# A change to a kernel

A Trainium2 kernel in raw Bass. Each change is traced through the code before it is run; then its result is given, and at the end why.

## The inputs

From the reference program:

~~~python
kernel_name = 'mk_gnn_resnorm_d2_gnn_r8_756aa2'
~~~

The reference program's inputs, by name, type and shape:

~~~text
x: float32 [12500, 256]
src: int32 [212500]
dst: int32 [212500]
edge_attr_4: float32 [212500, 4]
edge_attr_8: float32 [212500, 8]
node_vec1: float32 [12500, 1]
L0_gnn_sc_w0: float32 [64, 64]
L0_gnn_sc_w1: float32 [64, 64]
L0_gnn_lin1_w0: float32 [64, 64]
L0_gnn_lin1_w1: float32 [64, 64]
L0_gnn_fc_w1: float32 [8, 64]
L0_gnn_fc_w2: float32 [64, 256]
L0_gnn_lin2_w00: float32 [64, 64]
L0_gnn_lin2_w01: float32 [64, 64]
L0_gnn_lin2_w10: float32 [64, 64]
L0_gnn_lin2_w11: float32 [64, 64]
L1_gnn_lin_w: float32 [256, 256]
L1_gnn_att: float32 [8, 64]
L1_gnn_ln_w: float32 [256]
L1_gnn_ln_b: float32 [256]
~~~

## The kernel

This version passes the check below. Parts that the changes do not touch are left out, as marked.

~~~python
import math
from contextlib import ExitStack
import concourse.bass as bass
from concourse import mybir
from concourse.alu_op_type import AluOpType as ALU
F32 = mybir.dt.float32
I32 = mybir.dt.int32
ACT = mybir.ActivationFunctionType
AX = mybir.AxisListType.X
P = 128
NODES = 12500
EDGES = 212500
FEAT = 256
MUL = 64
SCALARS = 8
HEADS = 8
HEAD_DIM = FEAT // HEADS
BATCH = 7
BATCHES = 2 * math.ceil(NODES / P / BATCH / 2)
NODE_TILES = BATCHES * BATCH
NODES_PAD = NODE_TILES * P
TILES = 14
HALF = TILES // 2
# ... lines 24 to 26 left out
PER_ROW = EDGES_PAD // P
WINDOW = 128
TABLE = NODES_PAD + WINDOW
ROUNDS = math.ceil(NODES_PAD / WINDOW)
ROUND_BLOCK = 14
# ... lines 32 to 37 stand in the diff
GROUP_SUBS = 4
SUB_TILES = GROUP_SUBS * RUN
SUB_GROUPS = math.ceil(EDGES / (GROUP_SUBS * SUB))
SUBS = SUB_GROUPS * GROUP_SUBS
SUM_WIDE = 10 * MUL
# ... lines 43 to 48 left out
NEG_SLOPE = 0.2
C_S = math.sin(math.pi / 8.0)
C_X = math.cos(math.pi / 8.0)
CONV_SCALE = C_X / math.sqrt(20.0) / math.sqrt(2 * MUL)
SELF_SCALE = C_S / math.sqrt(MUL)
# ... lines 54 to 59 stand in the diff
def in_turns(eng, steps, turn, body, peeled=1):
# ... lines 61 to 66 stand in the diff
def is_pair(i, n):
    return type(i) is int and i == n
def wait_alone(eng, sem, value):
    eng.wait_ge(sem, value)
    eng.nop(nofuse=True)
class Phase:
# ... lines 73 to 77 left out
    def __exit__(self, *e):
        if e[0] is None:
            self.clear()
        return self.stack.__exit__(*e)
    def sb(self, name, shape, dt=F32):
        return self.stack.enter_context(self.nc.sbuf_tensor(f"{self.name}_{name}", shape, dt))
    def ps(self, name, shape, dt=F32):
        return self.stack.enter_context(self.nc.psum_tensor(f"{self.name}_{name}", shape, dt))
    def sem(self, name):
        s = self.stack.enter_context(self.nc.semaphore(f"{self.name}_{name}"))
        self.sems.append(s)
        return s
# ... lines 90 to 94 left out
def constants(nc, io, c):
    with Phase(nc, "const") as ph:
        loaded, ramped, zeroed, made = ph.sem("loaded"), ph.sem("ramped"), ph.sem("zeroed"), ph.sem("made")
        ones = ph.sb("ones", [P, P])
        with nc.Block() as block:
            @block.sync
            def _(sp):
                sp.dma_start(c["factor"][:], io["node_factor"]).then_inc(loaded, 16)
                for name in ("first_dst", "last_dst", "sub_first", "sub_last"):
# ... lines 104 to 115 left out
            def _(dve):
# ... lines 117 to 120 left out
                nc.vector.memset(c["sub_first"][:, 0:1], 0).then_inc(made, 1)
                dve.wait_ge(made, 4)
                for to, last, first in (("reach", "last_dst", "first_dst"), ("sub_reach", "sub_last", "sub_first")):
                    nc.vector.tensor_tensor(c[to][:], c[last][:], c[first][:], ALU.subtract).then_inc(made, 1)
                for to, of in (("step", "first_dst"), ("sub_step", "sub_first")):
                    nc.vector.tensor_tensor(c[to][:], c[of][:, 1:], c[of][:, 0:-1], ALU.subtract).then_inc(made, 1)
                nc.vector.tensor_copy(c["sub_start_f"][:], c["sub_first"][:]).then_inc(made, 1)
# ... lines 128 to 147 left out
def project_sources(nc, io, c, y):
    with Phase(nc, "lin1") as ph:
# ... lines 150 to 158 left out
        with nc.Block() as block:
            @block.sync
            def _(sp):
                def load(s, b):
                    sp.dma_start(xt[:, b].rearrange("p c j n -> p c (j n)"),
                                 xt_dram[:, :, bass.ds(s * BATCH * P, BATCH * P)]).then_inc(x_in[b], 16)
# ... lines 165 to 270 left out
def convolve_edges(nc, io, c, y, sums):
    with Phase(nc, "conv") as ph:
        fc1 = ph.sb("fc1", [P, P])
        fc2 = ph.sb("fc2", [P, 2, 4 * MUL])
        es = ph.sb("es", [P, 2, HALF * P])
        ids = ph.sb("ids", [P, 2, 2 * TILES], I32)
        ea = ph.sb("ea", [P, 2, TILES * 4])
        ht = ph.sb("ht", [P, 2, HALF, P])
        xg = ph.sb("xg", [P, 2, TILES, FEAT])
# ... lines 280 to 285 left out
        agg_s = ph.sb("agg_s", [P, 2, 8 * MUL])
# ... lines 287 to 310 left out
        with Phase(nc, "conv_r") as rs:
            place = place_windows(nc, c, rs, psum_a[0])
            meta_in = [rs.sem(f"meta_in{b}") for b in range(2)]
            rows_in = [[rs.sem(f"rows_in{b}_{k}") for k in range(TILES)] for b in range(2)]
# ... lines 315 to 317 left out
            ad_done, mids_done, agg_done = rs.sem("ad_done"), rs.sem("mids_done"), rs.sem("agg_done")
            copied, added = rs.sem("agg_copied"), rs.sem("added")
            def one_round():
                place()
                with nc.Block() as block:
# ... lines 323 to 340 left out
                    def _(pool):
                        def add_sums(g, b, first):
# ... lines 343 to 345 left out
                            at = pool.value_load(c["start_i"][0:1, bass.ds(g, 1)], min_val=0, max_val=NODES_PAD)
# ... lines 347 to 366 left out
                        for b in range(2):
                            for k in range(TILES):
                                pool.wait_ge(rows_in[b][k], 16 * GROUPS // 2)
                    @block.tensor
                    def _(pe):
                        def hidden(g, b, i, first):
                            pe.wait_ge(meta_in[b], 48 * (i + 1))
# ... lines 374 to 380 left out
                        def weigh(g, b, k, t, first):
                            pe.wait_ge(silu_done, g + 1)
                            if not first:
                                pe.wait_ge(mids_done, t - BANKS + 1)
                            nc.tensor.matmul(psum_w[(TILES * b + k) % BANKS][:, 0:4].rearrange("p q f -> p (q f)"),
                                             ht[:, b, k % HALF], fc2[:, k // HALF], start=True, stop=True,
                                             skip_group_check=True).then_inc(w_done, 1)
                        def pair(i, first, last):
# ... lines 389 to 392 left out
                            for b in range(2):
                                g = 2 * i + b
                                last_g = last and b == 1
                                for k in range(TILES):
# ... lines 397 to 408 left out
                                    pe.wait_ge(mids_done, t + 1)
                                    pe.wait_ge(ad_done, t + 1)
                                    nc.tensor.matmul(psum_a[b][:], sel[:, b, k],
                                                     mids[:, k % HALF].rearrange("p q f -> p (q f)"),
                                                     start=(k == 0), stop=(k == TILES - 1)).then_inc(agg_done, 1)
                        in_pairs(pe, GROUPS, pair)
                    @block.scalar
                    def _(act):
                        def silu(g, b, first):
                            act.wait_ge(h_done, g + 1)
                            if not first:
                                act.wait_ge(w_done, TILES * (g - 1))
                            flat = ht[:, b].rearrange("f k p -> f (k p)")
                            half = HALF * P // 2
                            for q in range(2):
                                a = nc.scalar.activation(flat[:, q * half:(q + 1) * half], psum_h[q][:, 0:half],
                                                         ACT.Silu, scale=1.0 / math.sqrt(SCALARS))
                            a.then_inc(silu_done, 1)
                        def copy_out(g, b, first):
                            act.wait_ge(agg_done, TILES * (g + 1))
                            if not first:
                                act.wait_ge(added, 16 * (g - 1))
                            nc.scalar.activation(agg_s[:, b], psum_a[b][:], ACT.Copy).then_inc(copied, 1)
                        def pair(i, first, last):
                            if first:
                                silu(0, 0, True)
                            for b in range(2):
                                g = 2 * i + b
                                for k in range(TILES):
# ... lines 438 to 443 left out
                                    nc.scalar.activation(mids[:, s, 0:4], raw[:, s, 0:4], ACT.Copy,
                                                         scale=ea[:, b, 4 * k:4 * k + 1]).then_inc(ad_done, 1)
# ... lines 446 to 449 left out
                    def _(dve):
                        def select(g, b, i, half, first):
                            if half == 0:
                                dve.wait_ge(meta_in[b], 48 * (i + 1))
# ... lines 454 to 457 left out
                                if not first:
                                    dve.wait_ge(agg_done, TILES * (g - 1))
# ... lines 460 to 464 left out
                        def dot_products(g, b, i, half):
                            n = 2 * g + half
                            for k in range(half * HALF, (half + 1) * HALF):
                                dve.wait_ge(rows_in[b][k], 16 * (i + 1))
                            shape = [P, HALF, 3, MUL]
                            part = slice(half * HALF, (half + 1) * HALF)
                            e = ea[:, b].rearrange("p (k f) -> p k f", f=4)[:, part, 1:4]
                            nc.vector.tensor_tensor(
                                dots[:], xg[:, b, part, MUL:].rearrange("p k (c f) -> p k c f", c=3),
# ... lines 474 to 480 left out
                        def pair(i, first, last):
# ... lines 482 to 485 left out
                            for b in range(2):
                                g = 2 * i + b
                                last_g = last and b == 1
                                for k in range(TILES):
# ... lines 490 to 492 left out
                                    if not (first and b == 0 and k < HALF):
                                        dve.wait_ge(agg_done, t - HALF + 1)
                                    w = psum_w[(TILES * b + k) % BANKS]
                                    m, x = mids[:, s], xg[:, b, k].rearrange("p (c f) -> p c f", c=4)
# ... lines 497 to 505 left out
                                    nc.vector.tensor_tensor(
                                        m[:, 4:7], raw[:, s, 4:5].to_broadcast([P, 3, MUL]),
                                        ea[:, b, 4 * k + 1:4 * k + 4].unsqueeze(2).to_broadcast([P, 3, MUL]),
                                        ALU.mult).then_inc(mids_done, 1)
                                    if k == 4:
                                        dot_products(g, b, i, 1)
                                    if k in (6, 8) and not last_g:
                                        select(g + 1, 1 - b, i + b, (k - 6) // 2, first and b == 0)
                                    if k == 11 and not last_g:
                                        dot_products(g + 1, 1 - b, i + b, 0)
                        in_pairs(dve, GROUPS, pair)
# ... lines 517 to 523 stand in the diff
    DEPTH = 8
# ... lines 525 to 535 stand in the diff
        agg_s = ph.sb("agg_s", [P, GROUP_SUBS, 4 * MUL])
        row_no = ph.sb("row_no", [P, 1])
        hand = ph.sb("hand", [P, SUBS])
# ... lines 539 to 545 stand in the diff
        psum_a = [ph.ps(f"a{b}", [P, 512]) for b in range(2)]
        psum_own = ph.ps("dve", [P, 512])
        ramp = psum_own[:, 0:ROWS]
# ... lines 549 to 563 stand in the diff
                for m in range(4):
                    nc.gpsimd.iota(row_no[ROWS * m:ROWS * (m + 1)], [[0, 1]], base=0, channel_multiplier=1,
                                   allow_small_or_imprecise_dtypes=True).then_inc(numbered, 1)
            @block.vector
            def _(dve):
                nc.vector.memset(fc1[:], 0.0).then_inc(zeroed, 1)
                nc.vector.memset(es[:], 0.0).then_inc(zeroed, 1)
# ... lines 571 to 575 left out
                nc.vector.tensor_copy(ramp, c["ramp"][:, 0:ROWS]).then_inc(set_up, 1)
                dve.wait_ge(set_up, 3)
                for m in range(4):
                    nc.vector.memset(mask[ROWS * m:ROWS * (m + 1), m:m + 1], 1.0).then_inc(set_up, 1)
# ... lines 580 to 603 left out
            def _(sp):
# ... lines 605 to 613 left out
                sp.dma_start(sums[NODES:NODES_PAD + ROWS, :], zeros[0:NODES_PAD + ROWS - NODES, :])\
                    .then_inc(cleared, 16)
                sp.wait_ge(cleared, 16)
                sp.wait_ge(weights_in, 16 * 8)
        with nc.Block() as block:
            @block.sync
# ... lines 620 to 626 stand in the diff
                                 io["sub_attr"][bass.ds(g, 1)].rearrange("o p k -> (o p) k")).then_inc(meta_in[b], 16)
                    sp.dma_start(es[0:2 * SCALARS, b], io["sub_scalars_t"][:, bass.ds(g * PAIRS * P, PAIRS * P)])\
                        .then_inc(meta_in[b], 16)
# ... lines 630 to 674 stand in the diff
                    if q == 0:
                        pe.wait_ge(meta_in[b], 48 * (i + 1))
                    if not (first and q == 0):
                        pe.wait_ge(silu_done, 2 * g + q)
                    part = slice(q * HALF_PAIRS * P, (q + 1) * HALF_PAIRS * P)
                    nc.tensor.matmul(psum_h[:, 0:HALF_PAIRS * P], fc1[:], es[:, b, part], start=True,
                                     stop=True).then_inc(h_done, 1)
                def weigh(g, b, u, early):
                    n = PAIRS * g + u
                    if u % HALF_PAIRS == 0:
                        pe.wait_ge(silu_done, 2 * g + 1 + u // HALF_PAIRS)
                    if not early:
                        pe.wait_ge(mids_done, 2 * n - 2)
                    for h in range(2):
                        part = slice(h * MUL, (h + 1) * MUL)
                        mm = nc.tensor.matmul(psum_w[:, 2 * (u % 2) + h, 0:4 * MUL], ht[part, b % 2, u], fc2[part],
                                              start=True, stop=True, skip_group_check=True)
                    mm.then_inc(w_done, 1)
                def add_up(g, b, i, k):
                    s, j = k // RUN, k % RUN
                    t = SUB_TILES * g + k
                    a = psum_a[s % 2]
                    x = mids[:, (SUB_TILES * b + k) % DEPTH]
                    if j == 0 and not (not has(i, b, -1) and s < 2):
                        pe.wait_ge(copied, GROUP_SUBS * g + s - 1)
                    pe.wait_ge(sel_done, t + 1)
                    pe.wait_ge(mids_done, t + 1)
                    for m in range(4):
                        w, of = (4 * MUL, x[:, 0:4]) if m == 0 else (2 * MUL, x[:, 3 + m::4 - m])
                        mm = nc.tensor.matmul(a[ROWS * m:ROWS * (m + 1), 0:w].rearrange("p (q f) -> p q f", f=MUL),
                                              sel[:, b % 2, k, m], of, start=(j == 0), stop=False,
                                              skip_group_check=True)
                    mm.then_inc(agg_done, 1)
                def hand_on(g, b, i, s):
                    if s > 0 or has(i, b, -1):
                        if s == 0:
                            pe.wait_ge(hand_done, g + 1)
                        pe.wait_ge(copied, GROUP_SUBS * g + s)
                        for m in range(4):
                            w = 4 * MUL if m == 0 else 2 * MUL
                            mm = nc.tensor.matmul(psum_a[s % 2][ROWS * m:ROWS * m + 1, 0:w], hand_col[:, b, s, m:m + 1],
                                                  agg_s[:, (s - 1) % GROUP_SUBS, 0:w], start=False, stop=True,
                                                  skip_group_check=True)
                        mm.then_inc(summed, 1)
                    else:
                        pe.wait_ge(hand_done, 1)
                        pe.wait_ge(agg_done, RUN)
                        pe.nop().then_inc(summed, 1)
                def turn(i):
                    if type(i) is int and i == 0:
# ... lines 725 to 747 stand in the diff
                def silu(g, b, q, early):
                    act.wait_ge(h_done, 2 * g + q + 1)
                    if q == 0 and not early:
                        act.wait_ge(w_done, PAIRS * (g - 1))
                    nc.scalar.activation(ht[:, b % 2, q * HALF_PAIRS:(q + 1) * HALF_PAIRS].rearrange("f u p -> f (u p)"),
                                         psum_h[:, 0:HALF_PAIRS * P], ACT.Silu, scale=1.0 / math.sqrt(SCALARS))\
                        .then_inc(silu_done, 1)
                def copy_out(g, s, early):
# ... lines 756 to 774 stand in the diff
            def _(dve):
                def place(g, b, i):
                    dve.wait_ge(meta_in[b], 48 * (i + 1))
                    shape = [P, GROUP_SUBS, RUN]
                    nc.vector.tensor_tensor(
# ... lines 780 to 785 stand in the diff
                        mask[:].unsqueeze(1).to_broadcast(shape), ALU.mult).then_inc(hand_done, 1)
                def select(g, b, k, early):
                    if k == 0:
                        dve.wait_ge(rel_done, g + 1)
                    if not early:
                        dve.wait_ge(agg_done, SUB_TILES * (g - 2) + k + 1)
                    shape = [P, 4, ROWS]
                    nc.vector.scalar_tensor_tensor(
                        out=sel[:, b % 2, k], in0=ramp.unsqueeze(1).to_broadcast(shape), scalar=rel[:, b % 2, k:k + 1],
                        in1=ea[:, b, k].unsqueeze(2).to_broadcast(shape), op0=ALU.is_equal,
                        op1=ALU.mult).then_inc(sel_done, 1)
                def products(g, b, i, u):
                    n, t, d = PAIRS * g + u, SUB_TILES * g + 2 * u, (SUB_TILES * b + 2 * u) % DEPTH
                    dve.wait_ge(w_done, n + 1)
                    if has(i, b, -1) or 2 * u >= DEPTH:
                        dve.wait_ge(agg_done, t + 2 - DEPTH)
                    for k in (2 * u, 2 * u + 1):
                        dve.wait_ge(rows_in[b][k], 16 * (i + 1))
                    w = psum_w[:, 2 * (u % 2):2 * (u % 2) + 2, 0:4 * MUL].rearrange("p h (q f) -> p h q f", f=MUL)
                    nc.vector.tensor_tensor(
                        mids[:, d:d + 2, 0::7], w[:, :, 0:2],
                        xg[:, b, 2 * u:2 * u + 2, 0:MUL].unsqueeze(2).to_broadcast([P, 2, 2, MUL]), ALU.mult)
                    shape = [P, 2, 3, MUL]
                    for h in range(2):
                        nc.vector.tensor_tensor(
                            mids[:, d + h, 1:7].rearrange("p (q c) f -> p q c f", q=2),
                            w[:, h, 2:4].unsqueeze(2).to_broadcast(shape),
                            xg[:, b, 2 * u + h, MUL:].rearrange("p (c f) -> p c f", c=3).unsqueeze(1)
                            .to_broadcast(shape), ALU.mult).then_inc(mids_done, 1)
# ... lines 815 to 832 stand in the diff
                in_subs(dve, turn)
def end_convolution(nc, io, c, sums, x1, xpa, att, chunks):
    TURN = 2 * BATCH - 1
    PAIR = 2 * BATCH
    with Phase(nc, f"mid{chunks}") as ph:
# ... lines 838 to 840 left out
        lin2 = ph.sb("lin2", [P, 6, P])
# ... lines 842 to 847 left out
        rows = ph.sb("rows", [P, 2, BATCH, chunks, P])
        rows_t = ph.sb("rows_t", [P, 2, chunks, P])
# ... lines 850 to 858 left out
        buffers = 2 if chunks == 4 else 1
# ... lines 860 to 865 left out
        stored = [ph.sem(f"stored{b}") for b in range(2)]
# ... lines 867 to 873 left out
        with nc.Block() as block:
            @block.sync
            def _(sp):
# ... lines 877 to 883 left out
                third = (0, 1, w10) if chunks == 4 else (0, 0, w01)
                fourth = (1, 0, w10) if chunks == 4 else (1, 1, w10)
# ... lines 886 to 888 left out
                block_matrix(sp, w_in, lin2_raw[:, 3 if chunks == 4 else 2, :], [fourth])
                block_matrix(sp, w_in, lin2_raw[:, 4, :], [(1, 0, w01)])
                block_matrix(sp, w_in, lin2_raw[:, 5, :], [(0, 1, w10)])
                sp.dma_start(att[NODES_PAD:TABLE, :], att_zero[:]).then_inc(att_out, 16)
                with nc.allow_non_contiguous_dma(reason="columns of the attention's block matrix, once"):
                    for h in range(HEADS):
                        at = h * HEAD_DIM % P
# ... lines 896 to 901 left out
            def _(dve):
# ... lines 903 to 908 left out
                nc.vector.tensor_scalar(lin2[:], lin2_raw[:], CONV_SCALE, None, ALU.mult).then_inc(w_made, 1)
# ... lines 910 to 927 left out
        with nc.Block() as block:
            @block.sync
            def _(sp):
                def load(s, b):
                    sp.dma_start(rows[:, b].rearrange("p j q f -> p (j q f)"), batch_rows(sums, s))\
                        .then_inc(x_in[b], 16)
                    sp.dma_start(xt[:, b].rearrange("p c j n -> p c (j n)"),
                                 xt_dram[:, :, bass.ds(s * BATCH * P, BATCH * P)]).then_inc(x_in[b], 16)
                    sp.dma_start(xn[:, b].rearrange("p j f -> p (j f)"), batch_rows(io["x"], s)).then_inc(x_in[b], 16)
# ... lines 937 to 942 left out
                def pair(i, first, last):
                    if first:
                        load(0, 0)
                        load(1, 1)
                    for b in range(2):
                        s = 2 * i + b
                        if not last:
                            wait_alone(sp, pre_done, BATCH * (s + 1))
                            load(s + 2, b)
                        wait_alone(sp, out_done, BATCH * (s + 1))
                        sp.dma_start(batch_rows(x1, s), out[:, b].rearrange("p j f -> p (j f)")).then_inc(stored[b], 16)
# ... lines 954 to 958 left out
                for b in range(2):
                    sp.wait_ge(stored[b], 16 * BATCHES // 2)
                    sp.wait_ge(proj_stored[b], 32 * BATCHES // 2)
            @block.tensor
            def _(pe):
                def pair(i, first, last):
                    def step(t, n, exists):
                        if exists(0):
# ... lines 967 to 971 left out
                            for q in range(chunks):
                                mm = nc.tensor.transpose(psum_s[n % buffers][:, q], rows[:, b, j, q], c["ident"][:])
                            mm.then_inc(s_turned, 1)
                        if exists(1):
# ... lines 976 to 980 left out
                            z = psum_z[r]
                            if chunks == 4:
                                for q in (2, 3):
                                    nc.tensor.matmul(z[:, 0:FEAT], rows_t[:, r, q],
# ... lines 985 to 995 stand in the diff
                                mm = nc.tensor.matmul(z[:, h * P:(h + 1) * P], xt[:, b, h, j], w_self[:, h],
                                                      start=False, stop=True, skip_group_check=True)
                            mm.then_inc(z_done, 1)
                        if exists(TURN):
# ... lines 1000 to 1020 left out
            def _(act):
                def pair(i, first, last):
                    def step(t, n, exists):
                        if exists(0):
# ... lines 1025 to 1027 left out
                            nc.scalar.activation(rows_t[:, n % 2], psum_s[n % buffers][:, 0:chunks], ACT.Copy).then_inc(s_copied, 1)
# ... lines 1029 to 1052 left out
            def _(dve):
                def pair(i, first, last):
                    def step(t, n, exists):
# ... lines 1056 to 1076 left out
                        if n % BATCH == 4 and exists(BATCH + 4):
# ... lines 1078 to 1081 left out
                            if exists(BATCH + 4 + PAIR):
                                dve.wait_ge(stored[b], 16 * (i + (n - BATCH) // PAIR))
# ... lines 1084 to 1090 left out
def source_maxima(nc, io, c, att, scores):
    with Phase(nc, "maxima") as ph:
# ... lines 1093 to 1116 left out
        rows_in = [[ph.sem(f"rows_in{b}_{k}") for k in range(TILES)] for b in range(2)]
# ... lines 1118 to 1228 left out
def attend_edges(nc, io, c, xpa, att, scores, sums):
    with Phase(nc, "att") as ph:
        ids = ph.sb("ids", [P, 2, 2 * TILES], I32)
        sc = ph.sb("sc", [P, 2, TILES, 2, HEADS])
        ai = ph.sb("ai", [WINDOW, 2, HEADS])
        xg = ph.sb("xg", [P, 2, TILES, FEAT + HEADS])
        agg_s = ph.sb("agg_s", [P, 2, FEAT + HEADS])
# ... lines 1236 to 1244 left out
        meta_in = [ph.sem(f"meta_in{b}") for b in range(2)]
        rows_in = [[ph.sem(f"rows_in{b}_{k}") for k in range(TILES)] for b in range(2)]
# ... lines 1247 to 1249 left out
        msg_done, agg_done = ph.sem("msg_done"), ph.sem("agg_done")
        copied, added = ph.sem("agg_copied"), ph.sem("added")
        place = place_windows(nc, c, ph, psum_a[0])
        def one_round():
            place()
            with nc.Block() as block:
                @block.sync
                def _(sp):
                    def pair(i, first, last):
                        for b in range(2):
# ... lines 1260 to 1267 left out
                            at = sp.value_load(c["start_i"][0:1, bass.ds(g, 1)], min_val=0, max_val=NODES_PAD)
# ... lines 1269 to 1271 left out
                def _(pool):
                    def add_sums(g, b, first):
# ... lines 1274 to 1276 left out
                        at = pool.value_load(c["start_i"][0:1, bass.ds(g, 1)], min_val=0, max_val=NODES_PAD)
# ... lines 1278 to 1421 left out
def attend_in_order(nc, io, c, xpa, att, sums):
    LINE = TILES + 2
    WIDE = FEAT + HEADS
    QUARTS = math.ceil(TILES / 4)
    PARTS = ((0, 4), (4, 8), (8, 11), (11, 14))
    with Phase(nc, "ord") as ph:
        ids = ph.sb("ids", [P, TURN, 2 * TILES], I32)
        near = ph.sb("near", [P, TURN, 2, TILES], I32)
        ai = ph.sb("ai", [WINDOW, TURN, HEADS])
        xg = ph.sb("xg", [P, TURN, TILES, WIDE])
        agg_s = ph.sb("agg_s", [P, 2, WIDE])
# ... lines 1433 to 1438 left out
        hand_col = ph.sb("hand_col", [P, TURN])
# ... lines 1440 to 1465 left out
        meta_in = [ph.sem(f"meta_in{b}") for b in range(TURN)]
        rows_in = [[ph.sem(f"rows_in{b}_{k}") for k in range(TILES)] for b in range(TURN)]
# ... lines 1468 to 1478 left out
        msg_done, agg_done, summed = ph.sem("msg_done"), ph.sem("agg_done"), ph.sem("summed")
        copied, stored = ph.sem("agg_copied"), ph.sem("stored")
# ... lines 1481 to 1486 left out
        def has(i, b, d):
            return type(i) is not int or 0 <= TURN * i + b + d < ATT_GROUPS
# ... lines 1489 to 1521 left out
        with nc.Block() as block:
            @block.sync
            def _(sp):
                def load(g, b, first):
                    if not first:
                        wait_alone(sp, below_done, g - TURN + 1)
                    sp.dma_start(ids[:, b], io["ids"][bass.ds(g, 1)].rearrange("o p k -> (o p) k"))\
                        .then_inc(meta_in[b], 16)
                    sp.dma_start(near[:, b].rearrange("p d k -> p (d k)"),
                                 io["near"][bass.ds(g, 1)].rearrange("o p k -> (o p) k")).then_inc(meta_in[b], 16)
                    at = sp.value_load(c["start_i"][0:1, bass.ds(g, 1)], min_val=0, max_val=NODES_PAD)
                    sp.dma_start(ai[:, b], att[bass.ds(at, WINDOW), HEADS:2 * HEADS]).then_inc(meta_in[b], 16)
                def store(g, b, first):
                    wait_alone(sp, copied, g + 1)
                    if not first:
                        wait_alone(sp, stored, 16 * g)
                    at = sp.value_load(c["start_i"][0:1, bass.ds(g, 1)], min_val=0, max_val=NODES_PAD)
                    sp.dma_start(sums[bass.ds(at, WINDOW), :], agg_s[:, b % 2]).then_inc(stored, 16)
# ... lines 1540 to 1570 left out
            def _(pe):
# ... lines 1572 to 1605 left out
                def hand_on(g, b, second):
# ... lines 1607 to 1612 left out
                    nc.tensor.matmul(psum_hand[:, WIDE:WIDE + HEADS], c["ident"][:, P - 1:P],
                                     tops[:, (b - 1) % TURN, 1], start=True, stop=True,
                                     skip_group_check=True).then_inc(handed, 1)
                def add_up(g, b, i, k):
                    pe.wait_ge(msg_done, TILES * g + k + 1)
                    nc.tensor.matmul(psum_a[b % 2][:, 0:WIDE], sel[:, b, k], xg[:, b, k], start=(k == 0),
                                     stop=(k == TILES - 1 and not has(i, b, -1)),
                                     skip_group_check=True).then_inc(agg_done, 1)
                def turn(i):
# ... lines 1622 to 1628 left out
                    for b in range(TURN):
# ... lines 1630 to 1632 left out
                        more = has(i, b, 1)
                        after, after_i = (b + 1) % TURN, i + (b + 1) // TURN
# ... lines 1635 to 1649 left out
                        if has(i, b, -1):
                            pe.wait_ge(carry_done, g)
                            nc.tensor.matmul(psum_a[b % 2][:, 0:WIDE], first_row[:], carry[:], start=False, stop=True,
                                             skip_group_check=True).then_inc(summed, 1)
# ... lines 1654 to 1658 left out
            def _(act):
# ... lines 1660 to 1684 left out
                def turn(i):
# ... lines 1686 to 1690 left out
                    for b in range(TURN):
# ... lines 1692 to 1694 left out
                        more = has(i, b, 1)
# ... lines 1696 to 1802 left out
                def weigh(g, b, part):
                    if part == 0:
                        dve.wait_ge(prob_done, g + 1)
                    k0, k1 = PARTS[part]
                    x = xg[:, b, k0:k1, 0:FEAT].rearrange("p k (h d) -> p k h d", h=HEADS)
                    nc.vector.tensor_tensor(
                        x, x, prob[:, k0:k1].unsqueeze(3).to_broadcast([P, k1 - k0, HEADS, HEAD_DIM]),
                        ALU.mult).then_inc(msg_done, k1 - k0)
# ... lines 1811 to 1863 left out
        rows_in = [ph.sem(f"rows_in{b}") for b in range(2)]
        x_in = [ph.sem(f"x_in{b}") for b in range(2)]
        stored = [ph.sem(f"stored{b}") for b in range(2)]
# ... lines 1867 to 1877 left out
                def load(s, b):
                    sp.dma_start(rows[:, b].rearrange(flat), batch_rows(heads, s)).then_inc(rows_in[b], 16)
                    sp.dma_start(xn[:, b].rearrange(flat), batch_rows(x1, s)).then_inc(x_in[b], 16)
                def store(s, b):
                    wait_alone(sp, out_done, s + 1)
                    sp.dma_start(batch_rows(out_dram, s), res[:, b].rearrange(flat)).then_inc(stored[b], 16)
# ... lines 1884 to 1998 left out
    sums = scratch("sum_rows", [TABLE, 8 * MUL])
# ... lines 2000 to 2102 left out
~~~

## The check

Each version is built for the chip and then run in the instruction-level simulator with its race detector on. The run must end, and the outputs must be finite and agree with the reference within bounds. A version can fail by a data race, a semaphore race, a deadlock, NaN or inf, wrong values, a read of memory that it has not written, or a refusal by the build. The simulator fills memory that was never written with NaN and refuses most reads of bytes that still belong to an earlier tile.

## Change 1, to the kernel above

~~~diff
--- before.py
+++ after.py
@@ -32,6 +32,7 @@
 BANKS = 4
 AHEAD = 3
 TURN = 4
+SUB_TURN = 2
 RUN = 3
 SUB = RUN * P
 ROWS = 32
@@ -54,6 +55,7 @@
 def in_pairs(eng, steps, body, peeled=1):
     for i in range(peeled):
         body(i, i == 0, False)
+    eng.addr_align(256, max_nops=32)
     with eng.Fori(peeled, steps // 2 - 1) as i:
         body(i, False, False)
     body(steps // 2 - 1, False, True)
@@ -61,6 +63,7 @@
     last = math.ceil(steps / turn) - 1
     for i in range(peeled):
         body(i)
+    eng.addr_align(256, max_nops=32)
     with eng.Fori(peeled, last) as i:
         body(i)
     body(last)
@@ -517,7 +520,7 @@
                 rs.clear()
             rounds(nc, c, one_round)
 def in_subs(eng, body, peeled=1):
-    in_turns(eng, SUB_GROUPS, TURN, body, peeled)
+    in_turns(eng, SUB_GROUPS, SUB_TURN, body, peeled)
 def convolve_in_order(nc, io, c, y, sums):
     PAIRS = SUB_TILES // 2
     HALF_PAIRS = PAIRS // 2
@@ -525,11 +528,11 @@
     with Phase(nc, "sub") as ph:
         fc1 = ph.sb("fc1", [P, P])
         fc2 = ph.sb("fc2", [P, 4 * MUL])
-        es = ph.sb("es", [P, TURN, PAIRS * P])
-        ids = ph.sb("ids", [P, TURN, 2, SUB_TILES], I32)
-        ea = ph.sb("ea", [P, TURN, SUB_TILES, 4])
+        es = ph.sb("es", [P, SUB_TURN, PAIRS * P])
+        ids = ph.sb("ids", [P, SUB_TURN, 2, SUB_TILES], I32)
+        ea = ph.sb("ea", [P, SUB_TURN, SUB_TILES, 4])
         ht = ph.sb("ht", [P, 2, PAIRS, P])
-        xg = ph.sb("xg", [P, TURN, SUB_TILES, FEAT])
+        xg = ph.sb("xg", [P, SUB_TURN, SUB_TILES, FEAT])
         rel = ph.sb("rel", [P, 2, SUB_TILES])
         sel = ph.sb("sel", [P, 2, SUB_TILES, 4, ROWS])
         mids = ph.sb("mids", [P, DEPTH, 8, MUL])
@@ -539,7 +542,7 @@
         step_f = ph.sb("step_f", [P, SUBS])
         start_b = ph.sb("start_b", [P, SUBS])
         mask = ph.sb("mask", [P, 4])
-        hand_col = ph.sb("hand_col", [P, TURN, GROUP_SUBS, 4])
+        hand_col = ph.sb("hand_col", [P, SUB_TURN, GROUP_SUBS, 4])
         zeros = ph.sb("zeros", [P, SUM_WIDE])
         psum_h = ph.ps("h", [P, 512])
         psum_w = ph.ps("w", [P, 4, 512])
@@ -549,15 +552,15 @@
         zeroed, weights_in, scaled = ph.sem("zeroed"), ph.sem("weights_in"), ph.sem("scaled")
         numbered, spread, stepped, set_up = ph.sem("numbered"), ph.sem("spread"), ph.sem("stepped"), ph.sem("set_up")
         cleared = ph.sem("cleared")
-        meta_in = [ph.sem(f"meta_in{b}") for b in range(TURN)]
-        rows_in = [[ph.sem(f"rows_in{b}_{k}") for k in range(SUB_TILES)] for b in range(TURN)]
+        meta_in = [ph.sem(f"meta_in{b}") for b in range(SUB_TURN)]
+        rows_in = [[ph.sem(f"rows_in{b}_{k}") for k in range(SUB_TILES)] for b in range(SUB_TURN)]
         h_done, silu_done, w_done = ph.sem("h_done"), ph.sem("silu_done"), ph.sem("w_done")
         rel_done, sel_done, mids_done = ph.sem("rel_done"), ph.sem("sel_done"), ph.sem("mids_done")
         hand_done, agg_done, summed = ph.sem("hand_done"), ph.sem("agg_done"), ph.sem("summed")
         copied = ph.sem("agg_copied")
         stored = [ph.sem(f"stored{s}") for s in range(GROUP_SUBS)]
         def has(i, b, d):
-            return type(i) is not int or 0 <= TURN * i + b + d < SUB_GROUPS
+            return type(i) is not int or 0 <= SUB_TURN * i + b + d < SUB_GROUPS
         with nc.Block() as block:
             @block.gpsimd
             def _(pool):
@@ -620,7 +623,7 @@
             def _(sp):
                 def load(g, b, first):
                     if not first:
-                        wait_alone(sp, agg_done, SUB_TILES * (g - TURN + 1))
+                        wait_alone(sp, agg_done, SUB_TILES * (g - SUB_TURN + 1))
                     sp.dma_start(ids[:, b].rearrange("p d k -> p (d k)"),
                                  io["sub_ids"][bass.ds(g, 1)].rearrange("o p k -> (o p) k")).then_inc(meta_in[b], 16)
                     sp.dma_start(ea[:, b].rearrange("p k f -> p (k f)"),
@@ -630,45 +633,44 @@
                 def store(g, first):
                     for s in range(GROUP_SUBS):
                         n = GROUP_SUBS * g + s
+                        at = sp.value_load(c["sub_first"][0:1, bass.ds(n, 1)], min_val=0, max_val=NODES_PAD)
                         wait_alone(sp, copied, n + 1)
                         if not (first and s == 0):
-                            wait_alone(sp, stored[s - 1], 64 * (g + 1 if s > 0 else g))
-                        at = sp.value_load(c["sub_first"][0:1, bass.ds(n, 1)], min_val=0, max_val=NODES_PAD)
-                        for m in range(4):
-                            w, col = (4 * MUL, 0) if m == 0 else (2 * MUL, 2 * MUL * (m + 1))
-                            sp.dma_start(sums[bass.ds(at, ROWS), col:col + w],
-                                         agg_s[ROWS * m:ROWS * (m + 1), s, 0:w]).then_inc(stored[s], 16)
+                            wait_alone(sp, stored[s - 1], 32 * (g + 1 if s > 0 else g))
+                        sp.dma_start(sums[bass.ds(at, ROWS), 0:8 * MUL].rearrange("r (m f) -> m r f", m=4),
+                                     agg_s[:, s, 0:2 * MUL]).then_inc(stored[s], 16)
+                        sp.dma_start(sums[bass.ds(at, ROWS), 8 * MUL:], agg_s[0:ROWS, s, 2 * MUL:]).then_inc(stored[s], 16)
                 def turn(i):
-                    for b in range(TURN):
-                        g = TURN * i + b
+                    for b in range(SUB_TURN):
+                        g = SUB_TURN * i + b
                         if has(i, b, 0):
-                            load(g, b, not has(i, b, -TURN))
-                        if has(i, b, -TURN):
-                            store(g - TURN, not has(i, b, -TURN - 1))
+                            load(g, b, not has(i, b, -SUB_TURN))
+                        if has(i, b, -SUB_TURN):
+                            store(g - SUB_TURN, not has(i, b, -SUB_TURN - 1))
                     if type(i) is int and i > 1:
-                        for g in range(TURN * i, SUB_GROUPS):
+                        for g in range(SUB_TURN * i, SUB_GROUPS):
                             store(g, False)
                         for s in range(GROUP_SUBS):
-                            sp.wait_ge(stored[s], 64 * SUB_GROUPS)
+                            sp.wait_ge(stored[s], 32 * SUB_GROUPS)
                 in_subs(sp, turn, 2)
             @block.gpsimd
             def _(pool):
                 def turn(i):
-                    for b in range(TURN):
-                        g = TURN * i + b
+                    for b in range(SUB_TURN):
+                        g = SUB_TURN * i + b
                         if not has(i, b, 0):
                             break
                         wait_alone(pool, meta_in[b], 48 * (i + 1))
                         for k in range(SUB_TILES):
-                            if has(i, b, -TURN):
-                                wait_alone(pool, mids_done, SUB_TILES * (g - TURN) + k + 1)
+                            if has(i, b, -SUB_TURN):
+                                wait_alone(pool, mids_done, SUB_TILES * (g - SUB_TURN) + k + 1)
                             nc.gpsimd.indirect_dma_start(xg[:, b, k], None, y,
                                                          bass.IndirectOffsetOnAxis(ids[:, b, 0, k:k + 1], 0))\
                                 .then_inc(rows_in[b][k], 16)
                 in_subs(pool, turn)
-                for b in range(TURN):
+                for b in range(SUB_TURN):
                     for k in range(SUB_TILES):
-                        pool.wait_ge(rows_in[b][k], 16 * len(range(b, SUB_GROUPS, TURN)))
+                        pool.wait_ge(rows_in[b][k], 16 * len(range(b, SUB_GROUPS, SUB_TURN)))
             @block.tensor
             def _(pe):
                 def hidden(g, b, i, q, first):
@@ -725,23 +727,24 @@
                         hidden(0, 0, 0, 0, True)
                         hidden(0, 0, 0, 1, True)
                         weigh(0, 0, 0, True)
-                    for b in range(TURN):
-                        g = TURN * i + b
+                        weigh(0, 0, 1, True)
+                    for b in range(SUB_TURN):
+                        g = SUB_TURN * i + b
                         if not has(i, b, 0):
                             break
                         more = has(i, b, 1)
-                        after, after_i = (b + 1) % TURN, i + (b + 1) // TURN
+                        after, after_i = (b + 1) % SUB_TURN, i + (b + 1) // SUB_TURN
                         for u in range(PAIRS):
                             if u in (1, 3) and more:
                                 hidden(g + 1, after, after_i, u // 2, False)
-                            if u + 1 < PAIRS:
-                                weigh(g, b, u + 1, u == 0 and not has(i, b, -1))
-                            elif more:
-                                weigh(g + 1, after, 0, False)
                             for k in (2 * u, 2 * u + 1):
                                 add_up(g, b, i, k)
                                 if k % RUN == RUN - 1:
                                     hand_on(g, b, i, k // RUN)
+                                if k == 2 * u and u + 2 < PAIRS:
+                                    weigh(g, b, u + 2, False)
+                                elif k == 2 * u and more:
+                                    weigh(g + 1, after, u + 2 - PAIRS, False)
                 in_subs(pe, turn)
             @block.scalar
             def _(act):
@@ -756,19 +759,19 @@
                     n = GROUP_SUBS * g + s
                     act.wait_ge(summed, n + 1)
                     if not early:
-                        act.wait_ge(stored[s], 64 * g)
+                        act.wait_ge(stored[s], 32 * g)
                     nc.scalar.activation(agg_s[:, s], psum_a[s % 2][:, 0:4 * MUL], ACT.Copy).then_inc(copied, 1)
                 def turn(i):
                     if type(i) is int and i == 0:
                         silu(0, 0, 0, True)
                         silu(0, 0, 1, True)
-                    for b in range(TURN):
-                        g = TURN * i + b
+                    for b in range(SUB_TURN):
+                        g = SUB_TURN * i + b
                         if not has(i, b, 0):
                             break
                         for s in range(GROUP_SUBS):
                             if s in (1, 2) and has(i, b, 1):
-                                silu(g + 1, (b + 1) % TURN, s - 1, not has(i, b, -1))
+                                silu(g + 1, (b + 1) % SUB_TURN, s - 1, not has(i, b, -1))
                             copy_out(g, s, not has(i, b, -1))
                 in_subs(act, turn)
             @block.vector
@@ -780,6 +783,9 @@
                         rel[:, b % 2].rearrange("p (s j) -> p s j", j=RUN), ids[:, b, 1].rearrange("p (s j) -> p s j", j=RUN),
                         start_b[:, bass.ds(GROUP_SUBS * g, GROUP_SUBS)].unsqueeze(2).to_broadcast(shape),
                         ALU.subtract).then_inc(rel_done, 1)
+                def place_hands(g, b, early):
+                    if not early:
+                        dve.wait_ge(summed, GROUP_SUBS * (g - 1))
                     shape = [P, GROUP_SUBS, 4]
                     nc.vector.tensor_tensor(
                         hand_col[:, b], hand[:, bass.ds(GROUP_SUBS * g, GROUP_SUBS)].unsqueeze(2).to_broadcast(shape),
@@ -815,18 +821,21 @@
                 def turn(i):
                     if type(i) is int and i == 0:
                         place(0, 0, 0)
+                        place_hands(0, 0, True)
                         for k in range(SUB_TILES):
                             select(0, 0, k, True)
-                    for b in range(TURN):
-                        g = TURN * i + b
+                    for b in range(SUB_TURN):
+                        g = SUB_TURN * i + b
                         if not has(i, b, 0):
                             break
                         more = has(i, b, 1)
-                        after, after_i = (b + 1) % TURN, i + (b + 1) // TURN
+                        after, after_i = (b + 1) % SUB_TURN, i + (b + 1) // SUB_TURN
                         if more:
                             place(g + 1, after, after_i)
                         for u in range(PAIRS):
                             products(g, b, i, u)
+                            if u == 2 and more:
+                                place_hands(g + 1, after, not has(i, b, -1))
                             if more:
                                 for k in (2 * u, 2 * u + 1):
                                     select(g + 1, after, k, not has(i, b, -1))
@@ -985,11 +994,11 @@
                                                      lin2[:, 2 * q - 2:2 * q].rearrange("p h f -> p (h f)"),
                                                      start=(q == 2), stop=False, skip_group_check=True)
                             for h in range(2):
-                                nc.tensor.matmul(z[:, h * P:(h + 1) * P], rows_t[:, r, h], lin2[:, h],
-                                                 start=(chunks == 5 and h == 0), stop=False, skip_group_check=True)
-                            for q in range(2, chunks if chunks == 5 else 2):
+                                nc.tensor.matmul(z[:, h * P:(h + 1) * P], rows_t[:, r, h * (chunks - 1) if chunks == 5 else h],
+                                                 lin2[:, h], start=(chunks == 5 and h == 0), stop=False, skip_group_check=True)
+                            for q in range(1, 4 if chunks == 5 else 1):
                                 nc.tensor.matmul(
-                                    z[:, 0:FEAT].rearrange("p (q f) -> p q f", f=MUL)[:, 0:q:q - 1], rows_t[:, r, q],
+                                    z[:, 0:FEAT].rearrange("p (q f) -> p q f", f=MUL)[:, 0:q + 1:q], rows_t[:, r, q],
                                     lin2[:, 2].rearrange("p (q f) -> p q f", f=MUL), start=False, stop=False,
                                     skip_group_check=True)
                             for h in range(2):
~~~

### Trace

1. The diff, hunk by hunk.
 - `SUB_TURN = 2` is added, and `in_pairs`/`in_turns` call `eng.addr_align(256, max_nops=32)` before each loop.
 - `in_subs` steps by `SUB_TURN`. `es`, `ids`, `ea`, `xg`, `hand_col`, `meta_in` and `rows_in` drop from 4 slots to 2.
 - sp: the load wait becomes `agg_done >= SUB_TILES * (g - 1)`. `value_load` moves above the waits. Four stores per sub become two, with `stored[s]` counted by 32 and new columns in `sums`.
 - pool: the wait distance becomes 2.
 - PE: `weigh` runs two pairs ahead and sits after `add_up` of an even k.
 - DVE: the `hand_col` write moves into `place_hands`, which waits on `summed`.
 - `end_convolution`: chunk indices of `rows_t` change.

2. Trip counts. 212500 / 1536 = 138.35, so `SUB_GROUPS` is 139, `SUB_TILES` 12 and `PAIRS` 6. `last = ceil(139/2) - 1` = 69. The loop covers i up to 68, so g up to 137, whose successor 138 exists; an always-true `has` is right inside it. In `body(69)`, b=0 is g=138 with no successor, and b=1 breaks on the compute engines. On sp (peeled 2), body(69) does load(138), store(136) and store(137), then `range(138, 139)` stores 138. Every group is stored once.

3. Does a two-slot reload overwrite bytes still in use? load(g) waits for `agg_done` 12(g-1), all adds through group g-2. For that group `es` was read by `hidden`, before silu, `weigh`, products and add. `ea` and `ids[:, b, 1]` were read before `sel_done`, and `ids[:, b, 0]` before `rows_in`. Each precedes the adds by a semaphore. Gather g waits `mids_done` 12(g-2)+k+1, after the readers of that `xg` tile. `meta_in[b]` cannot advance before its waiters pass, since its next increments follow those same adds. Final `rows_in` counts are 70 and 69 gathers. Closed.

4. Can lookahead of one deadlock? DVE runs `place(g + 1, ...)` before products(g), so it needs load(g+1), which needs `agg_done` 12g. By then DVE has issued products(g-1) and select(g). PE finishing group g-1 meets `weigh(g, b, 1)`, n = 6g+1, waiting `mids_done` 12g, already supplied, and `silu_done` 2g+1. That silu follows copy_out(g-1,0), which needs store(g-2). sp issues store(g-2) after load(g), whose wait is 12(g-1), and before load(g+1). At the start, load(0) and load(1) are free, load(2) waits 12, then store(0), then load(3) waits 24; group 0's copies need no store. No cycle appears.

5. `weigh` two ahead. Bank pairs are `2 * (u % 2) + h`. weigh n waits `mids_done` 2n-2, which is all of products(n-2), the last reader of the same pair. At u=0 of group 0, weigh 2 waits 2: products 0 finished. weigh 0 and 1 run early into banks not yet used in this Block. DVE reads one pair while PE writes the other, so no bank collision of the kind that the Trainium skill's PSUM page describes. Crossing groups, u=4 issues weigh(g+1,0) and u=5 weigh(g+1,1); six is even, so parity continues. The add before weigh(u+2) needs products(u), fed by the weigh issued two pairs earlier. silu waits: weigh u=3 needs 2g+2, made during the previous group; weigh(g+1,0) at u=4 needs 2g+3, whose `hidden` was issued at u=1, after which hand_on(g,0) frees copy_out(g,0). silu(g+1,0) waits `w_done` 6g, so `ht` is free. Closed.

6. The interleaved weigh lies inside an open accumulation in `psum_a`. Its `start=True` clears written bits only in its own bank of `psum_w`, so `psum_a` sums survive. PSUM still holds 1+4+2+1 = 8 banks.

7. `hand_col` with two slots. place_hands(g+1) overwrites the slot of g-1 and waits `summed >= GROUP_SUBS * (g - 1)` with its own g, so 4 times the caller's g: all of groups through g-1 handed on. It sits after products(g,2), whose weigh follows add_up(g,0), which PE reaches after hand_on(g-1,3); the wait adds no cycle. The reader `hand_on` at s=0 waits `hand_done` g+1, one increment per group; group 0 is placed before the loop. Group 1 is early into an untouched slot. Closed.

8. mids slots: `(12*b + k) % 8` gives bases 0, 4 for b = 0, 1, the alternation that 12g mod 8 has. `rel` and `sel` use b % 2 = g % 2; select(g+1,k) waits the add of group g-1's tile k.

9. Stores. Old layout: block m=0 filled columns 0..255, m=1..3 filled 256, 384, 512. New: block m's first 128 columns go to 128m, and `agg_s[0:ROWS, s, 2 * MUL:]` goes to 512..639. `sums` is 640 wide here, since `zeros` of `SUM_WIDE` fills its rows. The destination view is [4, 32, 128] and the source [128, 128]: both 16384 elements, flat order (m r) f. Is the differing shape refused? The partition is the source's dim 0 alone and the last dim is contiguous, so the Trainium skill's DMA rules are met; it does not say whether the builder compares shapes. This stays a residual risk.

10. Counts: two DMAs give 32 per sub and group. s=0 waits `stored[3]` at 32g, s>0 waits 32(g+1), copy_out waits 32g, the end 32*139. Each waits for full totals, so overlapping row windows land in order; the pair itself writes disjoint columns. The early `value_load` reads a constant made in an earlier phase.

11. Consumer: five chunks. Old chunks 0 and 1 met `lin2[:, h]`; new `h * (chunks - 1)` picks 0 and 4, where m=0's halves now lie. Old q=2..4 used `0:q:q-1`; new q=1..3 use `0:q + 1:q`, giving column blocks (0,1), (0,2), (0,3), the same targets for m=1..3. For four chunks h stays h and the range is empty, as before. Values match.

12. `addr_align` adds padding before the loops and touches no data or semaphore; its acceptance is builder behaviour that the Trainium skill does not settle.

13. No ordering, count or layout fault is found. The riskiest new access is the [4, 32, 128] store from a 128-partition source; element count and flat order close its values, with only builder acceptance unproved. The `psum_w` rewrite closes on `pe.wait_ge(mids_done, 2 * n - 2)`. The forecast is a pass, with a build refusal the leading alternative.

Verdict before the run: it passes the check (chance of passing: 80 in 100).

### Result

The version passed the check.

## Why change 1 passed

A near version failed with a data race:

~~~text
RaceCondition: Single-core race (core 0)
WRITE(sub_hand_col) without proper synchronization with prior op READ(sub_hand_col) which is PE instruction #275, but this WRITE is only synchronized with PE instructions through #274.
Prior Instruction I-1968 :  PE Matmult wait:S[sub_agg_copied]>=3 out=[dt.float32@sub_a1_set:[[512, 1], [1, 256]]] in=[dt.float32@sub_agg_s_set+512:[[1024, 128], [1, 256]], dt.float32@sub_hand_col_set+12:[[32, 128], [1, 1]]] start_tensor_calc=False stop_tensor_calc=True tile_size=(128, 32) tile_position=(0, 0) 
[cut]
~~~

From that version to this one:

~~~diff
--- before.py
+++ after.py
@@ -784,4 +784,7 @@
                         start_b[:, bass.ds(GROUP_SUBS * g, GROUP_SUBS)].unsqueeze(2).to_broadcast(shape),
                         ALU.subtract).then_inc(rel_done, 1)
+                def place_hands(g, b, early):
+                    if not early:
+                        dve.wait_ge(summed, GROUP_SUBS * (g - 1))
                     shape = [P, GROUP_SUBS, 4]
                     nc.vector.tensor_tensor(
@@ -819,4 +822,5 @@
                     if type(i) is int and i == 0:
                         place(0, 0, 0)
+                        place_hands(0, 0, True)
                         for k in range(SUB_TILES):
                             select(0, 0, k, True)
@@ -831,4 +835,6 @@
                         for u in range(PAIRS):
                             products(g, b, i, u)
+                            if u == 2 and more:
+                                place_hands(g + 1, after, not has(i, b, -1))
                             if more:
                                 for k in (2 * u, 2 * u + 1):
~~~

The tightest place is `hand_col`, now two slots deep: the write for group g+1 reuses the slot of group g-1, whose last reader on PE is `hand_on` at s=3. That reader comes after the last `add_up`, so the load wait `SUB_TILES * (g - SUB_TURN + 1)` does not cover it. Called for g+1, `place_hands` waits `summed >= 4g`, hence all four hand-ons of every group through g-1, and only then writes.

The near version lacks that wait and writes `hand_col` in `place`. Its message decodes exactly: `sub_hand_col_set+12` is slot 0, s=3, m=0; `sub_a1`, `agg_s` offset 512 (sub 2) and `wait:S[sub_agg_copied]>=3` all fit group 0. The write is likely that of group 2. Its only cover is `agg_done` 12, through `meta_in`; #275 is the m=0 matmul of group 0's `hand_on` at s=3, and PE #274 is likely the last matmul of the last add.

With four slots, `place` for g+1 reused the slot of g-3. Earlier `select(g, ...)` calls on DVE had waited for `agg_done` through group g-2, and PE issues those adds after `hand_on` of g-3.

The rule comes from the message and the code: an overwrite, on another engine, of what a compute instruction reads, with no drain of the reader's engine and no barrier between, must wait for a count raised by the reader itself, by a compute instruction behind it on the same engine, as the four-slot version did, or by work that had itself waited for such a count.

On a chip. No chip run of this version is shown, and a pass in the simulator leaves that open.

The trace in hindsight. The forecast was right, and step 7 decided it: it takes the wait as "4 times the caller's g" and covers the s=3 reader. Step 4 has a false detail: `weigh(g, b, 1)` is said to wait "`silu_done` 2g+1". `HALF_PAIRS` is 3, so `if u % HALF_PAIRS == 0` gives u=1 no silu wait; `weigh(g, b, 0)` makes that one. The chain to `store(g-2)` still stands. Step 9 inferred the 640-column `sums` from the `zeros` store, as its call is left out. The pass settles the doubts in steps 9 and 12: the builder accepts the [4, 32, 128] store and `addr_align`. Step 13 named the store as the riskiest access, though the near version broke at `hand_col`.

To carry over. When a ring of buffers is cut in depth, find the last reader of each buffer and check that the reuse wait covers that reader; a wait on an earlier instruction, such as the last add before a hand-on, does not cover it.
